# A change to a kernel

A Trainium2 kernel in raw Bass. Each change is traced through the code before it is run; then its result is given, and at the end why.

## The inputs

The reference program's inputs, by name, type and shape:

~~~text
L0_attn_a_x: float32 [2, 1024, 128]
L0_attn_a_w_qkv: float32 [384, 128]
L0_attn_a_w_proj: float32 [128, 128]
L0_attn_a_b_proj: float32 [128]
L0_attn_a_lambda_q1: float32 [4]
L0_attn_a_lambda_k1: float32 [4]
L0_attn_a_lambda_q2: float32 [4]
L0_attn_a_lambda_k2: float32 [4]
L0_attn_a_sub_norm_w: float32 [8]
L0_attn_b_Wq: float32 [128, 128]
L0_attn_b_Wk: float32 [128, 128]
L0_attn_b_Wv: float32 [128, 128]
L0_attn_b_Wo: float32 [128, 128]
L0_attn_b_bo: float32 [128]
L0_ffn_centroids: float32 [64, 128]
L0_ffn_expert_biases: float32 [64]
L0_ffn_Ws_up: float32 [128, 64]
L0_ffn_Ws_down: float32 [64, 128]
L0_ffn_W_up: float32 [64, 128, 64]
L0_ffn_W_down: float32 [64, 64, 128]
~~~

## The kernel

This version passes the check below. Parts that the changes do not touch are left out, as marked.

~~~python
from contextlib import ExitStack
import numpy as np
import concourse.bass as bass
from concourse import mybir
F32 = mybir.dt.float32
F32R = mybir.dt.float32r
BF16 = mybir.dt.bfloat16
ALU = mybir.AluOpType
ACT = mybir.ActivationFunctionType
AX_X = mybir.AxisListType.X
P = 128
BATCH, SEQ, DIM = 2, 1024, 128
# ... lines 13 to 15 left out
BANK = 512
NCH = TOK // BANK
LN_EPS = 1e-5
HEADS_A = 16
HD_A = DIM // HEADS_A // 2
# ... lines 21 to 41 left out
HD_B = DIM // HEADS_B
# ... lines 43 to 45 left out
E, F, TOPK = 64, 64, 8
PAIRS = E // 2
FULL = PAIRS // 2
WIDES = FULL + 1
LAG = 3
HPLACES = LAG + 1
# ... lines 52 to 72 left out
def ring_order(names):
    return {n: i for i, n in enumerate(names)}
A_ITEM = ring_order(["wT"] + [("xT", c) for c in range(NCH)] + [("va", c) for c in range(NCH)] + ["centT"])
D_ITEM = ring_order([("qk", j, c) for c in range(NCH) for j in range(2)])
SIDE = {
    NQ - 28: [("rms_squares", 0), ("rms_sums", 0)], NQ - 26: [("rms_root", 0)], NQ - 25: [("rms_scale", 0)],
    NQ - 19: [("heads_T", 0)], NQ - 17: [("proj", 0), ("stats", ("f", 0))], NQ - 16: [("norm", ("f", 0))],
    NQ - 13: [("x_T", ("f", 0))], NQ - 10: [("affinity", 0)], NQ - 9: [("top", 0)], NQ - 8: [("sum", 0)], NQ - 4: [("gate_T", 0)],
    (0, 4): [("heads_T", 1)], (0, 6): [("proj", 1)], (0, 7): [("stats", ("f", 1))],
    (0, 9): [("norm", ("f", 1))], (0, 12): [("x_T", ("f", 1))], (0, 15): [("affinity", 1)], (0, 17): [("top", 1)],
    (0, 20): [("sum", 1)], (0, 24): [("rms_squares", 1)], (0, 25): [("rms_sums", 1), ("gate_T", 1)],
    (0, 27): [("rms_root", 1)], (0, 28): [("rms_scale", 1)],
}
for n in (1, 2, 4):
    SIDE.update({
# ... lines 88 to 95 left out
        (n, 19): [("sum", n + 1)], (n, 24): [("gate_T", n + 1)],
    })
for n, b in ((2, 0), (4, 1)):
    SIDE.update({
# ... lines 100 to 109 left out
        (n + 1, 21): [("affinity", 2 * b + NCH)],
        (n + 1, 23): [("top", 2 * b + NCH)] + ([("x_T", ("b", 2))] if b == 0 else []),
        (n + 1, 25): [("sum", 2 * b + NCH)], (n + 1, 29): [("gate_T", 2 * b + NCH)],
    })
SIDE.update({
    (6, 1): [("stats", ("f", 7))], (6, 3): [("norm", ("f", 7))],
    (6, 6): [("x_T", ("f", 7))], (6, 8): [("y_T", 5)],
    (6, 10): [("affinity", 7)], (6, 12): [("top", 7)], (6, 15): [("sum", 7)], (6, 20): [("gate_T", 7)],
    (7, 8): [("y_T", 6)],
    (8, 0): [("y_T", 7)],
})
def full_before(g):
    n, w = divmod(g, WIDES)
# ... lines 123 to 132 stand in the diff
    "v_all", "out_b")])
LN = ring_order([("a", c) for c in range(NCH)] + [st[1] for k in SIDE_STEPS for st in SIDE[k] if st[0] == "stats"])
def score_banks():
    first, wide = R * (NQ - BODY + HEAD_Q), R * (NQ - LEAD + 1)
    bank = {n: 4 + n % 3 for n in range(first - 3, wide)}
    for n in range(wide, R * NQ):
        bank[n] = 3 if n == wide else bank[n - 4]
    before = {n: max((m for m in bank if m < n and bank[m] == bank[n]), default=None) for n in bank}
    return bank, before
SCORE_BANK, TILE_BEFORE = score_banks()
TAIL_BANK, SIDE_BANK = 1, 7
DOWN_BANKS = (4, 5)
def chunk_of(key):
    return key[1] % NCH
def hybrid_layer(nc, x, w_qkv, w_proj, b_proj, lam_q1, lam_k1, lam_q2, lam_k2, sub_w,
                 w_q, w_k, w_v, w_o, b_o, cent, e_bias, ws_up, ws_down, w_up, w_down, out):
    ctx = ExitStack()
    with ctx:
        used = {}
        def sb(name, shape, dt=F32, where=ctx):
            used[where] = used.get(where, 0) + int(np.prod(shape[1:])) * (2 if dt == BF16 else 4)
            return where.enter_context(nc.sbuf_tensor(name, shape, dt))
        def sem(name):
            return ctx.enter_context(nc.semaphore(name))
        X = sb("X", [P, NT, DIM])
        XC = sb("XC", [P, NT, DIM])
# ... lines 159 to 167 stand in the diff
        CT = sb("CT", [P, E]); WVT = sb("WVT", [P, DIM])
        T8 = sb("T8", [P, HD_B]); H16 = sb("H16", [P, HEADS_B])
        BLK = sb("BLK", [P, DIM])
        WB = sb("WB", [P, 4, DIM])
        BPROJ = sb("BPROJ", [P, DIM]); BO = sb("BO", [P, DIM]); EBIAS = sb("EBIAS", [P, E])
        SUBW = sb("SUBW", [P, 2, VD])
        LAM = sb("LAM", [P, 4, HD_A]); lam_p = sb("lam_p", [P, 2, HD_A]); lam_s = sb("lam_s", [P, 2])
        ln_st = sb("ln_st", [P, 2, 4, 6]); ln_mv = sb("ln_mv", [P, 2, 4, 2]); ln_ve = sb("ln_ve", [P, 2, 4])
        ln_inv = sb("ln_inv", [P, 2, 4]); ln_tmp = sb("ln_tmp", [P, 2, 4])
        rms_r = sb("rms_r", [P, TB * GPB * 2])
        POWER = sb("POWER", [P, 1])
        top8 = sb("top8", [P, 4, TOPK]); wsum = sb("wsum", [P, 4]); wrec = sb("wrec", [P, 4])
        lam_e = sb("lam_e", [P, 2]); neg_lam = sb("neg_lam", [P, 1])
        VALL = XC[:].rearrange("p t c -> p (t c)").rearrange("p (g t v) -> p g t v", g=NG, t=TB)
# ... lines 182 to 191 stand in the diff
        PR = sb("PR", [P, PRING, R, BANK], where=attn)
        KB = sb("KB", [P, 2, R, SEQ], BF16, where=attn)
        QB = sb("QB", [P, 2, SEQ], BF16, where=attn)
        VG = sb("VG", [P, 2, TB, 2, STRIP], where=attn)
        OTS = sb("OTS", [P, 2, BANK], where=attn)
        SHP = sb("SHP", [P, 2, 3 * R * TB], BF16, where=attn)
        SHT = sb("SHT", [3 * R * TB, 2, P], BF16, where=attn)
        ZERO = sb("ZERO", [P, R * TB], where=attn)
        front = used[attn]
        QA = sb("QA", [P, 2, R, SEQ], BF16, where=attn)
        KA = sb("KA", [P, 2, SEQ], BF16, where=attn)
        NEGMAX = sb("NEGMAX", [P, 2, R * TB], where=attn); SHR = sb("SHR", [P, R * TB], where=attn)
# ... lines 204 to 210 stand in the diff
        EN = sb("EN", [P, HEADS_B]); en_m = sb("en_m", [P, 1]); en_s = sb("en_s", [P, 1]); en_r = sb("en_r", [P, 1])
        MIXT = sb("MIXT", [P, DIM]); MIX = sb("MIX", [P, DIM]); VMIX = sb("VMIX", [P, BATCH, DIM])
        VP = sb("VP", [P, S0, S1]); RT = sb("RT", [P, SEQ])
        gap = (front - (used[ctx] - kept)) // 4
        if gap > 0:
            sb("gap", [P, gap])
        XH = sb("XH", [P, TOK], F32R); XL = sb("XL", [P, TOK], F32R)
        CWT = sb("CWT", [E, 2, BANK]); GATE = sb("GATE", [P, GSLOTS, 2, BANK])
        assert used[ctx] <= 207 * 1024, used[ctx]
        HSQ, CH = SQ[:, 0:TB, :], SQ[:, TB:TB + 4, 0:E]
        AFF, BI, EX, BR = (SQ[:, j:j + 2, :].rearrange("p t c -> p (t c)").rearrange("p (t e) -> p t e", e=E)
                           for j in (TB + 4, TB + 6, 0, 2))
        rms_s, rms_sd, rms_t = (SQ[:, TB + 4 + j, :] for j in range(3))
        PS = ctx.enter_context(nc.psum_tensor("PS", [P, 8, BANK], F32))
        q_stack = nc.dram_tensor("q_stack", (NG, R, STRIP, SEQ), BF16, kind="Internal").ap()
        k_stack = nc.dram_tensor("k_stack", (NG, R, STRIP, SEQ), BF16, kind="Internal").ap()
        gate_d = nc.dram_tensor("gate_d", (2 * NCH, E, BANK), F32, kind="Internal").ap()
        mixed_d = nc.dram_tensor("mixed_d", (BATCH, S0, HEADS_B, HD_B, S1), F32, kind="Internal").ap()
        shift_d = nc.dram_tensor("shift_d", (2, 3, R, SEQ), BF16, kind="Internal").ap()
        ld_x = [sem(f"ld_x{c}") for c in range(NCH)]
        ld_w, ld_mix, ld_exp, ld_b = (sem(n) for n in ("ld_w", "ld_mix", "ld_exp", "ld_b"))
        ld_up = sem("ld_up")
        ident_ok, identb_ok, const_ok = (sem(n) for n in ("ident_ok", "identb_ok", "const_ok"))
        a_full, a_free, d_full = sem("a_full"), sem("a_free"), sem("d_full")
        dve_step = sem("dve_step")
        pool_step = sem("pool_step")
        lam_in, lam_exp = sem("lam_in"), sem("lam_exp")
        qk_hi, qk_r1, qk_mid, qk_lo = (sem(n) for n in ("qk_hi", "qk_r1", "qk_mid", "qk_lo"))
        st_w = [sem(f"st_w{b}") for b in range(BATCH)]
        w_hi, w_lo = sem("w_hi"), sem("w_lo")
        xb_ok = sem("xb_ok")
        qa_ld = [sem(f"qa_ld{u}") for u in range(2)]
        kb_ld = [sem(f"kb_ld{u}") for u in range(2)]
        m_full, m_free, s_full, p_ready = (sem(n) for n in ("m_full", "m_free", "s_full", "p_ready"))
        av_done, o_evac, o_done, v_cp = (sem(n) for n in ("av_done", "o_evac", "o_done", "v_cp"))
        rd_ok, qa_zeroed, kb_zeroed = sem("rd_ok"), sem("qa_zeroed"), sem("kb_zeroed")
        sh_split, sh_w, sh_r = sem("sh_split"), sem("sh_w"), sem("sh_r")
        rms_sq, rms_var, rms_sd_ok, rms_r_ok, rms_step, heads_ok = (
            sem(n) for n in ("rms_sq", "rms_var", "rms_sd_ok", "rms_r_ok", "rms_step", "heads_ok"))
        side_full, side_free = sem("side_full"), sem("side_free")
        ln_var, ln_r_ok, ln_xn = sem("ln_var"), sem("ln_r_ok"), sem("ln_xn")
        bi_ok, top_ok, picked, wrec_ok = (sem(n) for n in ("bi_ok", "top_ok", "picked", "wrec_ok"))
        x_biased = sem("x_biased")
        xh_ok, xl_ok = sem("xh_ok"), sem("xl_ok")
        ex_ok, ch_ok = sem("ex_ok"), sem("ch_ok")
# ... lines 256 to 262 stand in the diff
        mix_r = [sem(f"mix_r{b}") for b in range(BATCH)]
        stored = sem("stored")
        block = ctx.enter_context(nc.Block())
        @block.sync
        def _(sp):
            x_rows = x.rearrange("b (n p) c -> p (b n) c", p=P)
            for c in range(NCH):
                sp.dma_start(X[:, 4 * c:4 * c + 4, :], x_rows[:, 4 * c:4 * c + 4, :]).then_inc(ld_x[c], 16)
                if c == 0:
                    sp.dma_start(WQKV[:], w_qkv.rearrange("(j p) c -> p j c", p=P)).then_inc(ld_w, 16)
                    sp.dma_start(WPRJ[:], w_proj).then_inc(ld_w, 16)
            sp.wait_ge(const_ok, 2)
            def fill_shift_rows(b):
# ... lines 276 to 278 left out
            def write_parts(b, part):
                for j, (stack, slots) in enumerate(((q_stack, Q_SLOTS), (k_stack, K_SLOTS))):
                    src = PARTS[:, part, j, b * SEQ:(b + 1) * SEQ]
                    places = [c for c, a in enumerate(slots) if a == part]
                    for c in places:
                        rows = stack[b * GPB:(b + 1) * GPB, :, HD_A * c:HD_A * (c + 1), :].rearrange("g r d n -> (g r) d n")
                        sp.dma_start(rows, src).then_inc(st_w[b], 16)
            def write_stacks(b):
                n = 2 * (NCH // BATCH) * (b + 1)
                for part, made in enumerate((qk_hi, qk_mid, qk_lo)):
# ... lines 289 to 292 left out
            def load(stack, tile, u, g, there):
                if tile is QB or tile is KA:
                    src = stack[bass.ds(g, 1), :, :, :].rearrange("o r s n -> (o r s) n")
                    sp.dma_start(tile[:, u, :], src).then_inc(there, 16)
                    return
                for r in range(R):
                    src = stack[bass.ds(g, 1), r, :, :].rearrange("o s n -> (o s) n")
                    sp.dma_start(tile[STRIP * r:STRIP * (r + 1), u, r, :], src).then_inc(there, 16)
# ... lines 301 to 353 left out
            for n in range(2 * NCH):
# ... lines 355 to 358 left out
                for w in range(FULL):
                    k = n * FULL + w
                    if k >= GSLOTS:
                        sp.wait_ge(hf_ok, k - GSLOTS + 1)
                    for h in range(2):
                        sp.dma_start(GATE[E * h:E * (h + 1), k % GSLOTS, :, :],
                                     gates[w, h].partition_broadcast(E)).then_inc(gate_ld[k % GSLOTS], 16)
# ... lines 366 to 373 left out
        @block.gpsimd
        def _(pool):
            nsteps = [0]
            def link(ins):
                nsteps[0] += 1
                ins.then_inc(pool_step, 1)
                pool.wait_ge(pool_step, nsteps[0])
            link(nc.gpsimd.memset(ident[:], 0.0))
            nc.gpsimd.affine_select(out=ident[:], in_=ident[:], compare_op=ALU.not_equal, fill=1.0, base=0,
                                    pattern=[[-1, P]], channel_multiplier=1).then_inc(ident_ok, 1)
            pool.wait_ge(ident_ok, 1)
            nc.gpsimd.tensor_copy(identb[:], ident[:]).then_inc(identb_ok, 1)
            nc.gpsimd.memset(ZEROS[:], 0.0).then_inc(const_ok, 1)
# ... lines 387 to 393 stand in the diff
                link(nc.gpsimd.tensor_scalar(t, t, -0.5, 1.5, ALU.mult, ALU.add))
                nc.gpsimd.tensor_tensor(r, r, t, op=ALU.mult).then_inc(done, 1)
            def root_inverse(r, t, v, done):
                link(nc.gpsimd.tensor_tensor(r, v, POWER[:].to_broadcast(list(v.shape)), op=ALU.pow))
                newton(r, t, v, done)
            def root_of(key):
                n = LN[key]
                pool.wait_ge(ln_var, n + 1)
                root_inverse(ln_inv[:, n % 2, :], ln_tmp[:, n % 2, :], ln_ve[:, n % 2, :], ln_r_ok)
            for c in range(NCH):
                root_of(("a", c))
            pool.wait_ge(ld_mix, 16 * 9)
            pool.wait_ge(ln_xn, NCH)
            nc.gpsimd.tensor_tensor(X[:], X[:], BPROJ[:].unsqueeze(1).to_broadcast([P, NT, DIM]), op=ALU.add).then_inc(xb_ok, 1)
# ... lines 408 to 415 stand in the diff
            link(nc.gpsimd.memset(VG[:], 0.0))
            link(nc.gpsimd.memset(VG[:, :, :, :, VD:VD + 1], 1.0))
            def values(u, g):
                pool.wait_ge(a_free, A_ITEM["va", NCH - 1] + 1)
                nc.gpsimd.tensor_copy(
                    VG[:, u, :, :, 0:VD],
                    VALL[:, bass.ds(g, 1), :, :].rearrange("p o t (h d) -> p (o t) h d", d=VD)).then_inc(v_cp, 1)
            def shift_parts(i, s):
                pool.wait_ge(m_free, i * ITEMS_PER_BODY + (ITEM["max", QPG * s + QPG - 1, 1] + 1))
                u, w = s % 2, R * TB
                nc.gpsimd.tensor_tensor(SHP[:, u, 0:w], NEGMAX[:, u, :], ZERO[:], op=ALU.add).then_inc(sh_split, 1)
                pool.wait_ge(sh_split, i * 8 + (4 * s + 1))
                nc.gpsimd.tensor_tensor(SHR[:], NEGMAX[:, u, :], SHP[:, u, 0:w], op=ALU.subtract).then_inc(sh_split, 1)
                pool.wait_ge(sh_split, i * 8 + (4 * s + 2))
                nc.gpsimd.tensor_tensor(SHP[:, u, w:2 * w], SHR[:], ZERO[:], op=ALU.add).then_inc(sh_split, 1)
                pool.wait_ge(sh_split, i * 8 + (4 * s + 3))
                nc.gpsimd.tensor_tensor(SHP[:, u, 2 * w:3 * w], SHR[:], SHP[:, u, w:2 * w], op=ALU.subtract).then_inc(sh_split, 1)
# ... lines 433 to 441 stand in the diff
                for s in (1, 2):
                    shift_parts(i, s)
                    pool.wait_ge(av_done, i * BODY + QPG * s)
                    values((s + 1) % 2, i * 2 + (s + 1))
            def side(where):
                for stage, arg in SIDE.get(where, ()):
                    if stage == "rms_scale":
                        heads = O[:, arg * GPB:(arg + 1) * GPB, :, :]
                        flat = heads.rearrange("p g t (h v) -> p (g t h) v", v=VD)
                        pool.wait_ge(rms_r_ok, arg + 1)
                        newton(rms_r[:], rms_t, rms_s, rms_step)
                        pool.wait_ge(v_cp, NG)
                        pool.wait_ge(rms_step, 2 * arg + 1)
# ... lines 455 to 462 left out
                    elif stage == "x_T" and arg[0] == "f":
                        cols = slice(chunk_of(arg) * BANK, (chunk_of(arg) + 1) * BANK)
                        pool.wait_ge(xh_ok, arg[1] + 1)
                        nc.gpsimd.tensor_tensor(XL[:, cols], XT[:, cols], XH[:, cols].bitcast(F32), op=ALU.subtract).then_inc(xl_ok, 1)
                    elif stage == "stats":
                        root_of(arg)
                    elif stage == "affinity":
                        pool.wait_ge(side_free, SIDE_ITEM["affinity", arg] + 1)
                        nc.gpsimd.tensor_tensor(BI, AFF, EBIAS[:].unsqueeze(1).to_broadcast([P, 4, E]), op=ALU.add).then_inc(bi_ok, 1)
                    elif stage == "top":
                        pool.wait_ge(top_ok, arg + 1)
                        pool.wait_ge(ex_ok, arg + 1)
                        nc.gpsimd.tensor_tensor(EX, EX, BR, op=ALU.mult).then_inc(picked, 1)
                    elif stage == "sum":
                        pool.wait_ge(wrec_ok, arg + 1)
                        nc.gpsimd.tensor_tensor(CH, EX, wrec[:].unsqueeze(2).to_broadcast([P, 4, E]), op=ALU.mult).then_inc(ch_ok, 1)
                    elif stage == "x_T":
# ... lines 480 to 504 stand in the diff
                n = A_ITEM[key]
                act.wait_ge(a_full, n + 1)
                nc.scalar.activation(dst, src(n % 4), ACT.Copy).then_inc(a_free, 1)
            evac("wT", WT[:].rearrange("p j c -> p (j c)"), lambda n: PS[:, n, :])
            def load_up(part):
# ... lines 510 to 516 stand in the diff
            for j, v in enumerate((lam_q1, lam_k1, lam_q2, lam_k2)):
                act.dma_start(LAM[:, j, :], v.partition_broadcast(P)).then_inc(ld_mix, 16)
            act.dma_start(BPROJ[:], b_proj.partition_broadcast(P)).then_inc(ld_mix, 16)
            act.dma_start(BO[:], b_o.partition_broadcast(P)).then_inc(ld_mix, 16)
            act.dma_start(EBIAS[:], e_bias.partition_broadcast(P)).then_inc(ld_mix, 16)
            for j in range(2):
                act.dma_start(SUBW[:, j, :], sub_w.partition_broadcast(P)).then_inc(ld_mix, 16)
            def high_and_middle(c):
                cols = slice(c * BANK, (c + 1) * BANK)
                for j in range(2):
                    n = D_ITEM["qk", j, c]
                    act.wait_ge(d_full, n + 1)
                    nc.scalar.activation(PARTS[:, 0, j, cols], PS[:, 4 + n % 4, :], ACT.Copy).then_inc(qk_hi, 1)
                for j in range(2):
                    n = D_ITEM["qk", j, c]
                    act.wait_ge(qk_r1, n + 1)
                    nc.scalar.activation(PARTS[:, 1, j, cols], R1[:, n % 2, :], ACT.Copy).then_inc(qk_mid, 1)
            for c in range(NCH):
                evac(("xT", c), XT[:, c * BANK:(c + 1) * BANK], lambda n: PS[:, n, :])
                if c:
                    high_and_middle(c - 1)
            high_and_middle(NCH - 1)
            act.dma_start(CENT[:], cent).then_inc(ld_b, 16)
            for j, w in enumerate((w_q, w_k, w_v, w_o)):
# ... lines 541 to 547 stand in the diff
                     lambda n: PS[:, n, :].rearrange("p (t g v) -> p t g v", t=4, g=GPB))
            n = A_ITEM["centT"]
            act.wait_ge(a_full, n + 1)
            nc.scalar.activation(CT[:], PS[:, n % 4, 0:E], ACT.Copy)
            nc.scalar.activation(WVT[:], PS[:, n % 4, E:E + DIM], ACT.Copy).then_inc(a_free, 1)
            act.wait_ge(qa_ld[0], 16 * (R + 1))
# ... lines 554 to 566 stand in the diff
                g = i * BODY + s
                if s >= HEAD_Q:
                    act.wait_ge(av_done, g - (PRING - 1))
                for r in range(R):
                    n = R * s + r
                    act.wait_ge(s_full, g * R + (r + 1))
                    nc.scalar.activation(PR[:, s % PRING, r, :], PS[:, SCORE_BANK.get(n, 4 + n % 3), :], ACT.Exp, scale=SCALE_A).then_inc(p_ready, 1)
                    if r == 0 and s >= 9 and (s - 9) % TB == 0:
                        evac_out(i, s)
            def evac_out(i, s):
                g, half = (s - 9) // QPG, (s - 9) // TB % 2
                act.wait_ge(av_done, i * BODY + (s - 1))
                before = ITEM["out", g - 1, half] + 1 if g else ITEM["out", g + 1, half] + 1 - ITEMS_PER_BODY
                assert before > 0
                act.wait_ge(m_full, i * ITEMS_PER_BODY + before)
                nc.scalar.activation(OTS[:, half, :], PS[:, 7, :], ACT.Copy).then_inc(o_evac, 1)
            def side_evac(item, dst, src, func=ACT.Copy):
                act.wait_ge(side_full, SIDE_ITEM[item] + 1)
                nc.scalar.activation(dst, src, func).then_inc(side_free, 1)
            def side(where):
                bank = TAIL_BANK if isinstance(where, int) else SIDE_BANK
                for item in SIDE.get(where, ()):
# ... lines 589 to 599 left out
                    elif stage == "heads_T":
                        side_evac(item, XT[:, arg * BANK:(arg + 1) * BANK], PS[:, bank, :])
                    elif stage == "x_T":
                        cols = slice(chunk_of(arg) * BANK, (chunk_of(arg) + 1) * BANK)
# ... lines 604 to 606 left out
                        if arg[0] == "b":
                            nc.scalar.activation(XT[:, cols], PS[:, bank, :], ACT.Copy).then_inc(side_free, 1)
                        else:
                            nc.scalar.activation(XT[:, cols], PS[:, bank, :], ACT.Copy)
                            nc.scalar.activation(XH[:, cols], PS[:, bank, :], ACT.Copy).then_inc(xh_ok, 1)
                            act.wait_ge(xh_ok, arg[1] + 1)
                            act.sem_inc(side_free, 1)
                    elif stage == "affinity":
                        side_evac(item, AFF, PS[:, bank, 0:4 * E].rearrange("p (t e) -> p t e", e=E))
                        act.wait_ge(side_free, SIDE_ITEM[item] + 1)
                        nc.scalar.activation(EX, AFF, ACT.Sigmoid).then_inc(ex_ok, 1)
                    elif stage == "gate_T":
                        if arg >= 2:
                            act.wait_ge(gate_w, 16 * (arg - 1))
                        side_evac(item, CWT[:, arg % 2, :], PS[0:E, bank, :])
                    elif stage == "soft_exp":
                        act.wait_ge(en_in, arg + 1)
                        nc.scalar.activation(EN[:], EN[:], ACT.Exp, scale=SCALE_B).then_inc(en_exp, 1)
                    elif stage == "v_all":
                        b, h = divmod(arg, 2)
                        if b:
                            act.wait_ge(mix_w[0], 16)
                        side_evac(item, VP[:, :, h * (S1 // 2):(h + 1) * (S1 // 2)],
                                  PS[:, bank, :].rearrange("p (j i) -> p i j", i=S0))
            for s in range(HEAD_Q):
                exp_quad(0, s)
            with act.Fori(0, LOOPS) as i:
                for s in range(HEAD_Q, HEAD_Q + BODY):
                    exp_quad(i, s)
            for s in range(NQ - BODY + HEAD_Q, NQ):
# ... lines 637 to 651 stand in the diff
                if is_full(g):
# ... lines 653 to 661 stand in the diff
                nc.scalar.activation(YS[:], PS[:, DOWN_BANKS[n % 2], :], ACT.Copy).then_inc(y_evac, 1)
            for g in range(2 * NCH * WIDES):
                n, w = divmod(g, WIDES)
# ... lines 665 to 675 stand in the diff
        def _(dve):
            nsteps = [0]
            def link(ins):
                nsteps[0] += 1
                ins.then_inc(dve_step, 1)
                dve.wait_ge(dve_step, nsteps[0])
            def stats(key):
                n, c = LN[key], chunk_of(key)
                for t in range(4):
                    last = nc.vector.bn_stats(ln_st[:, n % 2, t, :], X[:, 4 * c + t, :])
                link(last)
                for t in range(4):
                    last = nc.vector.bn_aggr(ln_mv[:, n % 2, t, :], ln_st[:, n % 2, t, :])
                link(last)
                nc.vector.tensor_scalar(ln_ve[:, n % 2, :], ln_mv[:, n % 2, :, 1], LN_EPS, None, ALU.add).then_inc(ln_var, 1)
            def norm(key):
                n, c = LN[key], chunk_of(key)
                dve.wait_ge(ln_r_ok, n + 1)
                for t in range(4):
                    last = nc.vector.tensor_scalar(XC[:, 4 * c + t, :], X[:, 4 * c + t, :], ln_mv[:, n % 2, t, 0:1],
                                                   ln_inv[:, n % 2, t:t + 1], ALU.subtract, ALU.mult)
                last.then_inc(ln_xn, 1)
            def rest_and_low(c):
                cols = slice(c * BANK, (c + 1) * BANK)
                for j in range(2):
                    n = D_ITEM["qk", j, c]
                    dve.wait_ge(qk_hi, n + 1)
                    nc.vector.tensor_tensor(R1[:, n % 2, :], PS[:, 4 + n % 4, :], PARTS[:, 0, j, cols], op=ALU.subtract).then_inc(qk_r1, 1)
                for j in range(2):
# ... lines 705 to 707 left out
                    nc.vector.tensor_tensor(PARTS[:, 2, j, cols], R1[:, n % 2, :], PARTS[:, 1, j, cols], op=ALU.subtract).then_inc(qk_lo, 1)
# ... lines 709 to 731 left out
            def max_quad(i, s):
                at = i * ITEMS_PER_BODY
                for key in quad_items(s):
# ... lines 735 to 748 left out
                    else:
# ... lines 750 to 763 left out
                        dst = O[:, bass.ds(i * 2 + gg, 1), 4 * half:4 * half + 4, :]
                        nc.vector.tensor_tensor(dst.rearrange("p o t (h v) -> p (o t) h v", v=VD),
                                                tm[:, :, :, 0, :], tm[:, :, :, 1, :], op=ALU.add).then_inc(o_done, 1)
            for s in range(-LEAD, HEAD_Q):
                if s == 0:
                    dve.wait_ge(lam_exp, 1)
                    link(nc.vector.tensor_tensor(neg_lam[:], lam_e[:, 1:2], lam_e[:, 0:1], op=ALU.subtract))
                    link(nc.vector.tensor_scalar(neg_lam[:], neg_lam[:], -LAMBDA_INIT, None, ALU.add))
                max_quad(0, s)
            with dve.Fori(0, LOOPS) as i:
                for s in range(HEAD_Q, HEAD_Q + BODY):
                    max_quad(i, s)
            def gated(g):
                h, k, z = full_before(g), g % HPLACES, 2 * (g % ZSLOTS)
# ... lines 778 to 794 stand in the diff
                    stage, arg = item
                    if item in SIDE_ITEM and stage in ("proj", "out_b", "y_T", "gram", "gram_k", "q_k", "energy", "mix_T", "v_mix"):
                        dve.wait_ge(side_full, SIDE_ITEM[item] + 1)
                    if stage == "rms_sums":
                        dve.wait_ge(rms_sq, arg + 1)
                        link(nc.vector.tensor_reduce(rms_s, HSQ.rearrange("p t c -> p (t c)").rearrange("p (m v) -> p m v", v=VD),
                                                     axis=AX_X, op=ALU.add))
                        nc.vector.tensor_scalar(rms_s, rms_s, 1.0 / VD, EPS_A, ALU.mult, ALU.add).then_inc(rms_var, 1)
                    elif stage == "rms_scale":
                        dve.wait_ge(rms_sd_ok, arg + 1)
                        nc.vector.reciprocal(rms_r[:], rms_sd).then_inc(rms_r_ok, 1)
                    elif stage in ("proj", "out_b"):
                        tiles = X[:, 4 * arg:4 * arg + 4, :].rearrange("p t c -> p (t c)")
# ... lines 808 to 831 left out
                    elif stage == "sum":
# ... lines 833 to 836 left out
                    elif stage == "gram":
                        nc.vector.tensor_copy(GRAM[:, arg, :], PS[:, bank, 0:DIM]).then_inc(side_free, 1)
                    elif stage == "gram_k":
                        nc.vector.tensor_copy(GK[:, arg, :], PS[:, bank, 0:DIM]).then_inc(side_free, 1)
                    elif stage == "q_k":
                        by_head = "p (h d) -> p h d"
                        link(nc.vector.tensor_tensor(QK[:].rearrange(by_head, d=HD_B), PS[:, bank, 0:DIM].rearrange(by_head, d=HD_B),
                                                     T8[:].unsqueeze(1).to_broadcast([P, HEADS_B, HD_B]), op=ALU.mult))
                        nc.vector.tensor_reduce(QKR[:], QK[:].rearrange(by_head, d=HD_B), axis=AX_X, op=ALU.add).then_inc(side_free, 1)
                    elif stage == "energy":
                        link(nc.vector.tensor_reduce(en_m[:], PS[:, bank, 0:HEADS_B], axis=AX_X, op=ALU.max))
                        nc.vector.tensor_scalar(EN[:], PS[:, bank, 0:HEADS_B], en_m[:], None, ALU.subtract).then_inc(side_free, 1)
# ... lines 849 to 854 left out
                        link(nc.vector.tensor_scalar(EN[:], EN[:], en_r[:], None, ALU.mult))
                        nc.vector.tensor_tensor(MIXT[:].rearrange("p (h d) -> p h d", d=HD_B),
                                                EN[:].unsqueeze(2).to_broadcast([P, HEADS_B, HD_B]),
                                                T8[:].unsqueeze(1).to_broadcast([P, HEADS_B, HD_B]), op=ALU.mult).then_inc(mix_in, 1)
                    elif stage == "mix_T":
                        nc.vector.tensor_copy(MIX[:], PS[:, bank, 0:DIM]).then_inc(side_free, 1)
                    elif stage == "v_mix":
                        nc.vector.tensor_copy(VMIX[:, arg, :], PS[:, bank, 0:DIM]).then_inc(side_free, 1)
            for s in range(NQ - BODY + HEAD_Q, NQ + 4):
                max_quad(0, s)
                side(s)
            dve.wait_ge(o_done, 2 * NG + 1)
            for g in range(2 * NCH * WIDES):
# ... lines 868 to 879 stand in the diff
            mm = nc.tensor.matmul
            def ring(key, items, full, free, put):
                n = items[key]
                if n >= 4:
                    pe.wait_ge(free, n - 3)
                put((0 if items is A_ITEM else 4) + n % 4).then_inc(full, 1)
            def transposes(tiles):
                def put(n):
                    for j, t in enumerate(tiles):
                        last = nc.tensor.transpose(PS[:, n, j * P:j * P + t.shape[0]], t, ident[0:t.shape[0], 0:t.shape[0]])
                    return last
                return put
            pe.wait_ge(ident_ok, 1)
            pe.wait_ge(ld_w, 32)
            ring("wT", A_ITEM, a_full, a_free, transposes([WQKV[:, j, :] for j in range(3)] + [WPRJ[:]]))
            def chunk(w, c):
                return lambda n: mm(PS[:, n, :], w, XT[:, c * BANK:(c + 1) * BANK], start=True, stop=True)
            def tokens(src, w, c):
                def put(n):
                    for j in range(4):
                        t = 4 * c + j
                        last = mm(PS[:, n, j * P:(j + 1) * P], src[:, t * P:(t + 1) * P], w, start=True, stop=True)
# ... lines 902 to 915 left out
            def centroids(n):
                nc.tensor.transpose(PS[:, n, 0:E], CENT[:], ident[0:E, 0:E])
                return nc.tensor.transpose(PS[:, n, E:E + DIM], WB[:, 2, :], ident[:])
# ... lines 919 to 923 left out
            def m_items(i, which):
                at = i * ITEMS_PER_BODY
                for key in which:
# ... lines 927 to 930 left out
                    if key[0] == "max":
# ... lines 932 to 935 left out
                        for h in range(2):
                            last = mm(PS[:, e + h, :], QA[:, u, r, nt * P:(nt + 1) * P], KA[:, u, h * BANK:(h + 1) * BANK],
# ... lines 938 to 948 left out
            def scores(i, s, r):
# ... lines 950 to 962 left out
                mm(PS[:, SCORE_BANK.get(n, 4 + n % 3), :], KB[:, u, r, mt * P:(mt + 1) * P], QB[:, u, half * BANK:(half + 1) * BANK],
                   start=True, stop=True).then_inc(s_full, 1)
            def weighted_values(i, s):
# ... lines 966 to 972 left out
                for r in range(R):
                    last = mm(PS[STRIP * r:STRIP * (r + 1), 7, :], VG[:, u, mt, r // 2, :], PR[:, s % PRING, r, :],
# ... lines 975 to 994 left out
            def side(where):
                bank = TAIL_BANK if isinstance(where, int) else SIDE_BANK
                for item in SIDE.get(where, ()):
# ... lines 998 to 1013 left out
                    elif stage == "affinity":
                        for j in range(4):
                            t = 4 * (arg % NCH) + j
                            last = mm(PS[:, bank, j * E:(j + 1) * E], XT[:, t * P:(t + 1) * P], CT[:], start=True, stop=True)
                    elif stage == "gate_T":
                        pe.wait_ge(ch_ok, arg + 1)
                        for j in range(4):
                            last = nc.tensor.transpose(PS[0:E, bank, j * P:(j + 1) * P], CH[:, j, :], ident[:])
# ... lines 1022 to 1024 left out
                    elif stage == "gram":
                        for j in range(TB):
                            t = XC[:, arg * TB + j, :]
                            last = mm(PS[:, bank, 0:DIM], t, t, start=j == 0, stop=j == TB - 1)
                    elif stage == "gram_k":
                        last = mm(PS[:, bank, 0:DIM], GRAM[:, arg, :], WB[:, 1, :], start=True, stop=True)
                    elif stage == "q_k":
                        last = mm(PS[:, bank, 0:DIM], WB[:, 0, :], GK[:, arg, :], start=True, stop=True)
                    elif stage == "energy":
                        pe.wait_ge(blk_ok, 1)
                        last = mm(PS[:, bank, 0:HEADS_B], BLK[:], QKR[:], start=True, stop=True)
                    elif stage == "mix_T":
                        pe.wait_ge(mix_in, arg + 1)
                        last = nc.tensor.transpose(PS[:, bank, 0:DIM], MIXT[:], ident[:])
                    elif stage == "v_mix":
                        last = mm(PS[:, bank, 0:DIM], WVT[:], MIX[:], start=True, stop=True)
# ... lines 1041 to 1056 left out
            def split3(dst, ah, al, bh, bl, first, last):
                mm(dst, ah, bh, start=first, stop=False)
                mm(dst, ah, bl, start=False, stop=False)
                return mm(dst, al, bh, start=False, stop=last)
            def up(g):
                n, w = divmod(g, WIDES)
                cols = slice(n % NCH * BANK, (n % NCH + 1) * BANK)
                if g >= ZSLOTS:
                    before = g - ZSLOTS
                    if is_full(before):
                        pe.wait_ge(hf_ok, full_before(before) + 1)
                    else:
                        pe.wait_ge(silu_ok, before + 1)
                for u in range(2 if w < FULL else 1):
                    j = 2 * w + u
                    wh, wl = (WUH[:, j * P:(j + 1) * P], WUL[:, j * P:(j + 1) * P]) if w < FULL else (WSUH[:], WSUL[:])
                    last = split3(PS[:, 2 * (g % ZSLOTS) + u, :], wh, wl, XH[:, cols], XL[:, cols], True, True)
                last.then_inc(z_full, 1)
            def down(g):
                n, w = divmod(g, WIDES)
# ... lines 1077 to 1093 stand in the diff
            up(0)
            for s in range(NQ, NQ + 4):
                quad(0, s, False)
            pe.wait_ge(m_free, len(ITEM))
            for g in range(2 * NCH * WIDES):
                n, w = divmod(g, WIDES)
                if w == 0 and n:
                    pe.wait_ge(xl_ok, n + 1)
                if g:
                    up(g)
                side((n, 2 * w))
                side((n, 2 * w + 1))
                if g >= LAG:
                    down(g - LAG)
            for g in range(2 * NCH * WIDES - LAG, 2 * NCH * WIDES):
# ... lines 1109 to 1114 left out
_OUTS = [((BATCH, SEQ, DIM), "float32")]
def kernel(**inputs):
# ... lines 1117 to 1126 left out
    for i, (shape, dtype) in enumerate(_OUTS):
# ... lines 1128 to 1132 left out
~~~

## The check

Each version is built for the chip and then run in the instruction-level simulator with its race detector on. The run must end, and the outputs must be finite and agree with the reference within bounds. A version can fail by a data race, a semaphore race, a deadlock, NaN or inf, wrong values, a read of memory that it has not written, or a refusal by the build. The simulator fills memory that was never written with NaN and refuses most reads of bytes that still belong to an earlier tile.

## Change 1, to the kernel above

~~~diff
--- before.py
+++ after.py
@@ -123,10 +123,6 @@
     return n * FULL + min(w, FULL)
 def is_full(g):
     return g % WIDES < FULL
-def low_on_pool(g):
-    return g % 2 == 1
-def lows_before(g, pool):
-    return sum(low_on_pool(k) == pool for k in range(g))
 SIDE_STEPS = sorted([k for k in SIDE if isinstance(k, int)]) + sorted([k for k in SIDE if not isinstance(k, int)])
 SIDE_ITEM = ring_order([st for k in SIDE_STEPS for st in SIDE[k] if st[0] in (
     "heads_T", "proj", "x_T", "affinity", "gate_T", "y_T", "gram", "gram_k", "q_k", "energy", "mix_T", "v_mix",
@@ -159,9 +155,9 @@
         SQ = sb("SQ", [P, NT, DIM])
         XT = sb("XT", [P, TOK])
         WUH = sb("WUH", [P, E * F], F32R); WUL = sb("WUL", [P, E * F], F32R)
-        WDH = sb("WDH", [P, PAIRS * DIM], F32R); WDL = sb("WDL", [P, PAIRS * DIM], F32R)
+        WD = sb("WD", [P, PAIRS * DIM])
         WSUH = sb("WSUH", [P, P], F32R); WSUL = sb("WSUL", [P, P], F32R)
-        WSDH = sb("WSDH", [P, DIM], F32R); WSDL = sb("WSDL", [P, DIM], F32R)
+        WSD = sb("WSD", [P, DIM])
         ident = sb("ident", [P, P]); identb = sb("identb", [P, P], BF16)
         WQKV = sb("WQKV", [P, 3, DIM]); WPRJ = sb("WPRJ", [P, DIM]); CENT = sb("CENT", [E, DIM])
         WT = sb("WT", [P, 4, DIM])
@@ -182,10 +178,10 @@
         O = XT[:].rearrange("p (g t v) -> p g t v", g=NG, t=TB)
         kept = used[ctx]
         prep = ExitStack()
-        RAWU = sb("RAWU", [P, E * F], where=prep); RAWD = sb("RAWD", [P, PAIRS * DIM], where=prep)
+        RAWU = sb("RAWU", [P, E * F], where=prep)
         PARTS = sb("PARTS", [P, 3, 2, TOK], BF16, where=prep)
         R1 = SQ[:, 0:2 * BANK // DIM, :].rearrange("p t c -> p (t c)").rearrange("p (j n) -> p j n", j=2)
-        RAWSU = sb("RAWSU", [P, P], where=prep); RAWSD = sb("RAWSD", [P, DIM], where=prep)
+        RAWSU = sb("RAWSU", [P, P], where=prep)
         ZEROS = sb("ZEROS", [P, SEQ], BF16, where=prep); ONES = sb("ONES", [P, SEQ], BF16, where=prep)
         prep.close()
         attn = ExitStack()
@@ -204,7 +200,6 @@
         RD = sb("RD", [P, 4 * R], where=attn); TM = sb("TM", [P, 4 * R, VD], where=attn)
         attn.close()
         HF = sb("HF", [P, HPLACES, 2, BANK])
-        HH = sb("HH", [P, HPLACES, 2, BANK], F32R); HL = sb("HL", [P, HPLACES, 2, BANK], F32R)
         YS = sb("YS", [P, BANK])
         GRAM = sb("GRAM", [P, BATCH, DIM]); GK = sb("GK", [P, BATCH, DIM])
         QK = sb("QK", [P, DIM]); QKR = sb("QKR", [P, HEADS_B])
@@ -256,7 +251,7 @@
         z_full, silu_ok, hf_ok = (sem(n) for n in ("z_full", "silu_ok", "hf_ok"))
         gate_w = sem("gate_w")
         gate_ld = [sem(f"gate_ld{k}") for k in range(GSLOTS)]
-        hh_ok, hl_ok, hl_pool, down_ok = sem("hh_ok"), sem("hl_ok"), sem("hl_pool"), sem("down_ok")
+        down_ok = sem("down_ok")
         y_evac = sem("y_evac")
         blk_ok, en_in, en_exp, mix_in = (sem(n) for n in ("blk_ok", "en_in", "en_exp", "mix_in"))
         mix_w = [sem(f"mix_w{b}") for b in range(BATCH)]
@@ -387,7 +382,7 @@
             nc.gpsimd.memset(ONES[:], 1.0).then_inc(const_ok, 1)
             link(nc.gpsimd.memset(POWER[:], -0.5))
             link(nc.gpsimd.memset(RAWSU[:], 0.0))
-            nc.gpsimd.memset(RAWSD[:], 0.0).then_inc(const_ok, 1)
+            nc.gpsimd.memset(WSD[:], 0.0).then_inc(const_ok, 1)
             def newton(r, t, v, done):
                 link(nc.gpsimd.tensor_tensor(t, r, r, op=ALU.mult))
                 link(nc.gpsimd.tensor_tensor(t, t, v, op=ALU.mult))
@@ -408,8 +403,7 @@
             def low_weights(n, dst, src, hi):
                 pool.wait_ge(w_hi, n + 1)
                 nc.gpsimd.tensor_tensor(dst[:], src[:], hi[:].bitcast(F32), op=ALU.subtract).then_inc(w_lo, 1)
-            low_weights(0, WDL, RAWD, WDH)
-            low_weights(1, WUL, RAWU, WUH)
+            low_weights(0, WUL, RAWU, WUH)
             for b in range(BATCH):
                 pool.wait_ge(st_w[b], STACK_WRITES)
             nc.gpsimd.memset(KB[:].bitcast(F32), 0.0).then_inc(kb_zeroed, 1)
@@ -433,9 +427,8 @@
                 pool.wait_ge(sh_split, i * 8 + (4 * s + 4))
             values(0, 0)
             values(1, 1)
-            for n, (dst, src, hi) in enumerate(((WSUL, RAWSU, WSUH), (WSDL, RAWSD, WSDH))):
-                low_weights(n + 2, dst, src, hi)
-            pool.wait_ge(w_lo, 4)
+            low_weights(1, WSUL, RAWSU, WSUH)
+            pool.wait_ge(w_lo, 2)
             link(nc.gpsimd.memset(ZERO[:], 0.0))
             shift_parts(0, 0)
             with pool.Fori(0, LOOPS) as i:
@@ -480,25 +473,14 @@
                         tiles = X[:, 4 * arg[1]:4 * arg[1] + 4, :]
                         pool.wait_ge(ln_xn, LN[arg] + 1)
                         nc.gpsimd.tensor_tensor(tiles, tiles, BO[:].unsqueeze(1).to_broadcast([P, 4, DIM]), op=ALU.add).then_inc(x_biased, 1)
-            def low(g):
-                pool.wait_ge(hh_ok, g + 1)
-                if g >= HPLACES:
-                    pool.wait_ge(down_ok, g - HPLACES + 1)
-                k, u = g % HPLACES, 2 if is_full(g) else 1
-                nc.gpsimd.tensor_tensor(HL[:, k, 0:u, :], HF[:, k, 0:u, :], HH[:, k, 0:u, :].bitcast(F32),
-                                        op=ALU.subtract).then_inc(hl_pool, 1)
             for where in range(NQ - BODY + HEAD_Q, NQ):
                 if where == NQ - 19:
                     shift_parts(0, NG - 1)
                 side(where)
             for g in range(2 * NCH * WIDES):
                 n, w = divmod(g, WIDES)
-                if g and low_on_pool(g - 1):
-                    low(g - 1)
                 side((n, 2 * w))
                 side((n, 2 * w + 1))
-            if low_on_pool(2 * NCH * WIDES - 1):
-                low(2 * NCH * WIDES - 1)
         @block.scalar
         def _(act):
             def evac(key, dst, src):
@@ -510,7 +492,7 @@
                 es = slice(part * E // 4, (part + 1) * E // 4)
                 act.dma_start(RAWU[:].rearrange("d (e f) -> d e f", f=F)[:, es, :],
                               w_up[es, :, :].rearrange("e d f -> d e f")).then_inc(ld_up, 16)
-            act.dma_start(RAWD[:].rearrange("p (j d) -> p j d", d=DIM),
+            act.dma_start(WD[:].rearrange("p (j d) -> p j d", d=DIM),
                           w_down.rearrange("(j e) f d -> (e f) j d", e=2)).then_inc(ld_exp, 16)
             load_up(0)
             load_up(1)
@@ -541,7 +523,7 @@
                 act.dma_start(WB[:, j, :], w).then_inc(ld_b, 16)
             act.wait_ge(const_ok, 3)
             act.dma_start(RAWSU[:, 0:F], ws_up).then_inc(ld_exp, 16)
-            act.dma_start(RAWSD[0:F, :], ws_down).then_inc(ld_exp, 16)
+            act.dma_start(WSD[0:F, :], ws_down).then_inc(ld_exp, 16)
             for c in range(NCH):
                 b, h = c // 2, c % 2
                 evac(("va", c), VALL[:, b * GPB:(b + 1) * GPB, h * 4:(h + 1) * 4, :].rearrange("p g t v -> p t g v"),
@@ -554,13 +536,12 @@
             load_up(2)
             load_up(3)
             act.wait_ge(ld_exp, 48)
-            for n, (dst, src) in enumerate(((WDH, RAWD), (WUH, RAWU), (WSUH, RAWSU), (WSDH, RAWSD))):
-                if n == 1:
-                    act.wait_ge(ld_up, 16 * 4)
+            act.wait_ge(ld_up, 16 * 4)
+            for dst, src in ((WUH, RAWU), (WSUH, RAWSU)):
                 nc.scalar.activation(dst[:], src[:], ACT.Copy).then_inc(w_hi, 1)
             act.wait_ge(lam_in, 1)
             nc.scalar.activation(lam_e[:], lam_s[:], ACT.Exp).then_inc(lam_exp, 1)
-            act.wait_ge(w_lo, 4)
+            act.wait_ge(w_lo, 2)
             for b in range(BATCH):
                 act.wait_ge(st_w[b], STACK_WRITES)
             def exp_quad(i, s):
@@ -637,15 +618,6 @@
                 exp_quad(0, s)
                 side(s)
             evac_out(0, NQ + 1)
-            def high(g):
-                if g >= HPLACES:
-                    act.wait_ge(down_ok, g - HPLACES + 1)
-                if is_full(g):
-                    act.wait_ge(hf_ok, full_before(g) + 1)
-                else:
-                    act.wait_ge(silu_ok, g + 1)
-                k, u = g % HPLACES, 2 if is_full(g) else 1
-                nc.scalar.activation(HH[:, k, 0:u, :], HF[:, k, 0:u, :], ACT.Copy).then_inc(hh_ok, 1)
             def silu(g):
                 act.wait_ge(z_full, g + 1)
                 z = 2 * (g % ZSLOTS)
@@ -653,9 +625,7 @@
                     nc.scalar.activation(PS[:, z:z + 2, :], PS[:, z:z + 2, :], ACT.Silu).then_inc(silu_ok, 1)
                     return
                 if g >= HPLACES:
-                    act.wait_ge(hh_ok, g - HPLACES + 1)
-                    act.wait_ge(hl_ok, lows_before(g - HPLACES + 1, False))
-                    act.wait_ge(hl_pool, lows_before(g - HPLACES + 1, True))
+                    act.wait_ge(down_ok, g - HPLACES + 1)
                 nc.scalar.activation(HF[:, g % HPLACES, 0, :], PS[:, z, :], ACT.Silu).then_inc(silu_ok, 1)
             def chunk_sum(n):
                 act.wait_ge(down_ok, (n + 1) * WIDES)
@@ -665,11 +635,8 @@
                 if n and w == LAG:
                     chunk_sum(n - 1)
                 silu(g)
-                if g:
-                    high(g - 1)
                 side((n, 2 * w))
                 side((n, 2 * w + 1))
-            high(2 * NCH * WIDES - 1)
             chunk_sum(2 * NCH - 1)
             side((2 * NCH, 0))
         @block.vector
@@ -778,17 +745,8 @@
                 dve.wait_ge(silu_ok, g + 1)
                 dve.wait_ge(gate_ld[h % GSLOTS], 32 * (h // GSLOTS + 1))
                 if g >= HPLACES:
-                    dve.wait_ge(hh_ok, g - HPLACES + 1)
-                    dve.wait_ge(hl_ok, lows_before(g - HPLACES + 1, False))
-                    dve.wait_ge(hl_pool, lows_before(g - HPLACES + 1, True))
+                    dve.wait_ge(down_ok, g - HPLACES + 1)
                 nc.vector.tensor_tensor(HF[:, k, :, :], PS[:, z:z + 2, :], GATE[:, h % GSLOTS, :, :], op=ALU.mult).then_inc(hf_ok, 1)
-            def low(g):
-                if g >= HPLACES:
-                    dve.wait_ge(down_ok, g - HPLACES + 1)
-                dve.wait_ge(hh_ok, g + 1)
-                k, u = g % HPLACES, 2 if is_full(g) else 1
-                nc.vector.tensor_tensor(HL[:, k, 0:u, :], HF[:, k, 0:u, :], HH[:, k, 0:u, :].bitcast(F32),
-                                        op=ALU.subtract).then_inc(hl_ok, 1)
             def side(where):
                 bank = TAIL_BANK if isinstance(where, int) else SIDE_BANK
                 for item in SIDE.get(where, ()):
@@ -868,12 +826,8 @@
                 n, w = divmod(g, WIDES)
                 if is_full(g):
                     gated(g)
-                if g and not low_on_pool(g - 1):
-                    low(g - 1)
                 side((n, 2 * w))
                 side((n, 2 * w + 1))
-            if not low_on_pool(2 * NCH * WIDES - 1):
-                low(2 * NCH * WIDES - 1)
             side((2 * NCH, 0))
         @block.tensor
         def _(pe):
@@ -1077,17 +1031,17 @@
                 k = g % HPLACES
                 if w == 0 and n >= 2:
                     pe.wait_ge(y_evac, n - 1)
-                pe.wait_ge(hh_ok, g + 1)
-                if low_on_pool(g):
-                    pe.wait_ge(hl_pool, lows_before(g + 1, True))
+                if w < FULL:
+                    pe.wait_ge(hf_ok, full_before(g) + 1)
                 else:
-                    pe.wait_ge(hl_ok, lows_before(g + 1, False))
+                    pe.wait_ge(silu_ok, g + 1)
                 for u in range(2 if w < FULL else 1):
                     j = 2 * w + u
-                    wh, wl = (WDH[:, j * DIM:(j + 1) * DIM], WDL[:, j * DIM:(j + 1) * DIM]) if w < FULL else (WSDH[:], WSDL[:])
-                    last = split3(PS[:, DOWN_BANKS[n % 2], :], wh, wl, HH[:, k, u, :], HL[:, k, u, :], j == 0, w == FULL)
+                    last = mm(PS[:, DOWN_BANKS[n % 2], :], WD[:, j * DIM:(j + 1) * DIM] if w < FULL else WSD[:], HF[:, k, u, :],
+                              start=j == 0, stop=w == FULL)
                 last.then_inc(down_ok, 1)
             assert ITEM["out", NG - 1, 1] % 2 == 1
+            pe.wait_ge(ld_exp, 16 * 3)
             pe.wait_ge(xl_ok, 1)
             pe.wait_ge(side_free, SIDE_ITEM["gate_T", 0] + 1)
             pe.wait_ge(m_free, ITEM["out", NG - 1, 1])
~~~

### Trace

1. Hunks in the diff's order.
- `low_on_pool` and `lows_before` go.
- `WDH`/`WDL` become one F32 `WD`, and `WSDH`/`WSDL` become `WSD`, all in `ctx`.
- `RAWD` and `RAWSD` leave `prep`.
- `HH` and `HL` leave `ctx`.
- Semaphores `hh_ok`, `hl_ok`, `hl_pool` go; `down_ok` stays.
- Pool: memset of `WSD` instead of `RAWSD`; `low_weights` keeps n = 0 (`WUL`) and n = 1 (`WSUL`); `w_lo` wait 4 becomes 2; `low` goes.
- ACT: DMAs go to `WD` and `WSD`; two `w_hi` activations remain; `w_lo` wait is 2; `high` goes; `silu` waits `down_ok`.
- DVE: `gated` waits `down_ok`; `low` goes.
- PE: `down` waits `hf_ok` or `silu_ok`, one fp32 `mm` per `u`; a `ld_exp` wait of 48 is added.

2. Is `WD` complete before PE reads it? `ld_exp` receives 16 from the `WD` load, 16 from `RAWSU` and 16 from `WSD`, total 48. `pe.wait_ge(ld_exp, 16 * 3)` precedes `up(0)` and every `down`. Only the full count passes, which is what the Trainium skill (DMA: Bandwidth & Descriptors) asks for. Rows F to 127 of `WSD` come from the Pool memset; ACT's `wait_ge(const_ok, 3)` precedes the `WSD` DMA, and `const_ok` gets `ZEROS`, `ONES`, `WSD` = 3. Closed.

3. HF ring, HPLACES = 4. At g = 4, `gated` waits `down_ok` ≥ 1, so `down(0)` has finished reading place 0. `down` for g = 0 needs `hf_ok` ≥ 1. For g = 16 (w = 16 = FULL, since PAIRS 32 gives FULL 16 and WIDES 17), `silu` waits `down_ok` ≥ 13 and writes place 0, last read by `down(12)`, and `down(16)` waits `silu_ok` ≥ 17. Deadlock? PE at iteration g issues `up(g)` then `down(g-3)`, so g = 4 needs `down(0)`, issued at iteration 3. No cycle. At the end, `down_ok` reaches 8·17 = 136 and `chunk_sum(7)` waits 136.

4. Operand legality of `down`: `WD` slice [128,128] F32, `HF[:, k, u, :]` [128,512] F32, output one bank of 512 fp32. Start is at j == 0 only and stop at w == FULL, one group per bank, banks 4 and 5 alternating with `y_evac`. Legal, and fp32 is no less precise than the split.

5. Layout of the overlay region. `prep` opens at `kept`, closes, and `attn` opens at the same base. What moves when `RAWD` (32·128·4 = 16 KiB) leaves?
Before: `RAWU` 0–16 KiB, `RAWD` 16–32, `PARTS` (3·2·2048·2 = 24 KiB) 32–56, `RAWSU` 56–56.5, `RAWSD` 56.5–57, `ZEROS` 57–59, `ONES` 59–61.
After: `RAWU` 0–16, `PARTS` 16–40, `RAWSU` 40–40.5, `ZEROS` 40.5–42.5, `ONES` 42.5–44.5.

6. What lies at 40 KiB in `attn`? R = 4 (128 partitions in strips of 32) gives `PR` 8 KiB per PRING slot, `KB` 2·4·1024·2 = 16 KiB, `QB` 4, `VG` 4 (2·8·2·32·4), `OTS` 4, `SHP` 384 B, `SHT` 512 B, `ZERO` 128 B. PRING is on a line left out. With PRING = 4: `PR` 0–32, `KB` 32–48, `QB` 48–52, `VG` 52–56, `OTS` 56–60, then up to exactly 61 KiB, where `front` is taken and `QA` begins. That matches the old end of `ONES`, 61 KiB. PRING 2 or 3 would have put the old `RAWSU` inside `QA`, while ACT waits `qa_ld[0]` before reading `RAWSU`; the version that passes rules those out. PRING = 5 would put `KB` at 40–56. Under either 4 or 5, the new `RAWSU` at 40–40.5 KiB is inside `KB`; with 4 it is the start of `KB[:, 1, 0, :]`.

7. Who uses `RAWSU` and who writes `KB`, and what orders them? Pool sequence: `low_weights(0, WUL, RAWU, WUH)` waits `w_hi` ≥ 1; then `st_w[b]`; then `nc.gpsimd.memset(KB[:].bitcast(F32), 0.0).then_inc(kb_zeroed, 1)`; later `values(0, 0)`, `values(1, 1)`, then `low_weights(1, WSUL, RAWSU, WSUH)`, which reads `RAWSU`.
ACT sequence: `WUH` (`w_hi` = 1), then `WSUH` from `RAWSU` (`w_hi` = 2).
Pool's memset has waited only for `w_hi` ≥ 1. The ACT read of `RAWSU` is the second activation, and nothing before the memset waits for `w_hi` ≥ 2. `st_w` counts stores from SP, which do not involve that ACT read. So the memset and the ACT read are unordered.

8. Could timing or another edge order it? Pool's subtraction over 4096 columns is long and ACT's 128-column copy short, so ACT probably reads real data first; that is timing, not a wait. The Trainium skill (Architecture — The Big Picture) says the engines run in parallel and synchronise only through semaphores. The pair stays open.

9. The second reader makes it worse. `low_weights(1, ...)` runs after the memset in Pool's own order, so it subtracts from zeros. `WSUL` would then be about −`WSUH`, cancelling most of the shared up projection. Such a result is finite but wrong. In the old layout `RAWSU` at 56 KiB sat in `OTS`, written by ACT only after its own `w_lo` wait, so it was safe.

10. Other moved buffers: `ZEROS`/`ONES` at 40.5–44.5 also fall in `KB`; their readers are SP DMAs in `fill_shift_rows`, left out, so no verdict there. In `ctx`, losing `HH`/`HL` makes `gap` positive, so `XH` starts at `front`; `GATE` then begins near 81 KiB, over `NEGMAX`, `RD`, `TM`. The waits before the first `GATE` load are left out. Space shrinks, so the 207 KiB assert holds.

11. Forecast. The `down` rewrite, its waits and the HF ring hold. The fault is that shrinking `prep` slides `RAWSU` under `KB`, and Pool's `KB` memset has no order with ACT's read of `RAWSU` for `WSUH`. This is met during preparation, on every schedule, ahead of the wrong `WSUL` values that would follow. The race detector should report it first.

Verdict before the run: it fails with a data race (chance of passing: 6 in 100).

### Result

The version failed with a data race.

~~~text
RaceCondition: Single-core race (core 0)
WRITE(KB) without proper synchronization with prior op READ(RAWSU) which is Activation instruction #50, but this WRITE is only synchronized with Activation instructions through #49.
Prior Instruction I-1244 : ACT Activation out=[dt.float32r@WSUH_set:[[128, 128], [1, 128]]] in=[dt.float32@RAWSU_set:[[128, 128], [1, 128]], 0, 1, 0] func=ActivationFunctionType.Copy  update:S[w_hi]++1
Current Instruction I-826 :  PL Memset wait:S[st_w1]>=224 out=[dt.float32@KB_set:[[4096, 128], [1, 4096]]] mode=Const constant=0  update:S[kb_zeroed]++1
~~~

## Trying a fix

Step 7 found this: `READ(RAWSU)`, Activation #50, is the `WSUH` copy; the Pool memset of `KB` is ordered only through #49, the `WUH` copy. A 16 KiB filler restores RAWSU's old place. Step 10's `GATE` slide gets a wider `gap`, ending the overlap with `RD` and `TM`.

~~~diff
--- before.py
+++ after.py
@@ -180,4 +180,5 @@
         prep = ExitStack()
         RAWU = sb("RAWU", [P, E * F], where=prep)
+        sb("prep_gap", [P, PAIRS * DIM], where=prep)
         PARTS = sb("PARTS", [P, 3, 2, TOK], BF16, where=prep)
         R1 = SQ[:, 0:2 * BANK // DIM, :].rearrange("p t c -> p (t c)").rearrange("p (j n) -> p j n", j=2)
@@ -207,5 +208,5 @@
         MIXT = sb("MIXT", [P, DIM]); MIX = sb("MIX", [P, DIM]); VMIX = sb("VMIX", [P, BATCH, DIM])
         VP = sb("VP", [P, S0, S1]); RT = sb("RT", [P, SEQ])
-        gap = (front - (used[ctx] - kept)) // 4
+        gap = (max(front, used[attn] - 8 * (TOK + BANK)) - (used[ctx] - kept)) // 4
         if gap > 0:
             sb("gap", [P, gap])
~~~

`RAWSU` returns to 56 KiB, likely in `OTS`, clear of `KB`, and `PARTS` to its old place. `XH`, `XL` and `CWT` take 20480 bytes, so `GATE` now begins where `attn` ends. The filler lies in the overlay and `WD` freed 16 KiB, so the space total is safe. The risk is in `YS`, `GRAM`, `VP` and `RT`, which slid down by 32 KiB to lie likely over `PR`; their first writes seem to follow attention. Chance of passing: 84 in 100.

The patched version passed the check.

The run confirms that the two hunks together pass; it tested neither alone, and the patched version was not run on a chip. The filler cures the fault through layout, adding no wait and giving up nothing of the change. The `gap` hunk, 960 bytes wider, rests partly on left-out waits for `GATE` and is not proven needed. Another place is `low_weights(1, WSUL, RAWSU, WSUH)`, moved before the memset, with a wait for `w_lo` ≥ 2 or an explicit drain between the two; this was not run, and it would leave `RAWSU`, `ZEROS` and `ONES` under `KB`.

## Why change 1 failed

The rule comes from the code and the message: two engines may touch the same SBUF bytes, at least one of them writing, only if a semaphore or a barrier orders them. The first kernel lacked that order too: its Pool waited `w_hi` to 2 before the memset, while `WSUH` was the third activation. Only the address protected it.

A chip would be harmed (not run). Pool reads `RAWSU` again in `low_weights(1, WSUL, RAWSU, WSUH)`, after its own memset of those bytes, so `WSUL` is wrong whatever the timing. The architecture page also calls unsynced concurrent access a real hazard.

The trace in hindsight. Step 7 decided it, and steps 5 and 6 supply the address.

Step 6 rested on PRING, which is on a left-out line, and its exclusion of PRING 2 is thin: `QA` would span 45 to 61 KiB, so the old `RAWSU` at 56 lies in the second half, which a wait on `qa_ld[0]` does not show to be loaded. The result settles it: `KB` holds 40 KiB only for PRING 4 or 5. Step 9's remark that the old `RAWSU` sat in `OTS` needs PRING 4; with 5 the bytes at 56 KiB would be `QB`.

Step 9's wrong `WSUL` follows from the code but was not run; in the patched version the overlap behind it is gone. Step 10's doubts about `ZEROS`, `ONES` and `GATE` rest on left-out lines. The message does not settle them, and neither does the passing run, since the patched version moves all three out of those overlaps.

To carry over. When a change removes a buffer from a region that later buffers overlay, recompute the offset of every buffer allocated after it, and for each new overlap look for the wait between the old buffer's last use on each engine and the new buffer's first write.
